# A change to a kernel

A Trainium2 kernel in raw Bass. Each change is traced through the code before it is run; then its result is given, and at the end why.

## The inputs

From the reference program:

~~~python
kernel_name = 'mk_adj_resnorm_d4_adj_r2_ce3f48'
~~~

The reference program's inputs, by name, type and shape:

~~~text
x: float32 [5120, 64]
adj: float32 [5120, 5120]
L0_gnn_W_u: float32 [64, 64]
L0_gnn_diag_u: float32 [2048]
L0_gnn_par_u: float32 [2]
L0_gnn_W_i: float32 [64, 64]
L0_gnn_diag_i: float32 [3072]
L0_gnn_par_i: float32 [2]
L0_gnn_ln_gamma: float32 [64]
L0_gnn_ln_beta: float32 [64]
L2_gnn_W: float32 [128, 64]
L2_gnn_b: float32 [64]
L3_gnn_weight: float32 [4, 64, 64]
L3_gnn_bias: float32 [64]
~~~

## The kernel

This version passes the check below. Parts that the changes do not touch are left out, as marked.

~~~python
from contextlib import ExitStack
import concourse.bass as bass
from concourse import mybir
F32 = mybir.dt.float32
ALU = mybir.AluOpType
ACT = mybir.ActivationFunctionType
AX = mybir.AxisListType
P = 128
LN_EPS = 1e-5
L2_EPS = 1e-12
def build(nc, x, adj, w_u, diag_u, par_u, w_i, diag_i, par_i, gamma, beta, l2_w, l2_b, l3_w, l3_b, out):
    N, F = x.shape
    BLK = 512
    NB = N // BLK
    TB = BLK // P
    NT = N // P
    UB = diag_u.shape[0] // BLK
    UT = UB * TB
    SWEEPS = 6
    HEAD = (0,) + (SWEEPS - 1) * (2,)
    SLOW_ENDS = (1, 2)
    QUICK_ENDS = (3, 4)
    REACH = 12
    HOLD, HELD = (3, 5), 3
    HT = TB // 2
    RING, NAT, NAT_FAR = 12, 6, 2
    SLOTS = 16
    BLOCKS = NB * NB
    COLUMN = NB // 2
    assert NB % 2 == 0 and RING >= NB + 2 and RING + NAT - NAT_FAR == SLOTS
    at_dram = nc.dram_tensor("a_transposed", [NB, NB, P, TB * BLK], F32, kind="Internal").ap()
# ... lines 32 to 35 left out
    with ctx:
        def sb(name, shape, dt=F32):
            return ctx.enter_context(nc.sbuf_tensor(name, shape, dt))
        def pb(name):
            return ctx.enter_context(nc.psum_tensor(name, [P, BLK], F32))
        def sem(name):
            return ctx.enter_context(nc.semaphore(name))
        blk = sb("blk", [P, SLOTS, TB, BLK])
        rows = sb("rows", [P, NT, F])
        part = sb("part", [P, N])
        row_part = sb("row_part", [P, NT, NB])
        inv_deg = sb("inv_deg", [P, NT])
        u_rows = sb("u_rows", [P, TB, F])
        u_turned = sb("u_turned", [P, BLK])
        x_turned = u_turned[0:F, :]
        ta, tb_, tc, centred = (sb(f"temp{k}", [P, TB, F]) for k in range(4))
        stats = sb("stats", [P, TB, nc.vector.BN_STATS_DIM])
        mean_var = sb("mean_var", [P, TB, nc.vector.BN_AGGR_DIM])
        row_sum = sb("row_sum", [P, TB])
        power_in = sb("power_in", [P, TB])
        power_out = sb("power_out", [P, TB])
        ident = sb("ident", [P, P])
        ident2 = sb("ident2", [P, F])
        w0 = sb("w0", [P, 2, F])
        first_copy = sb("first_copy", [P, 1])
        w2x = sb("w2x", [P, 2, F])
        w3x = sb("w3x", [P, 2, F])
        x_close = sb("x_close", [P, TB, F])
        twice = sb("twice", [P, 2, F])
        wide = sb("wide", [P, 2, 2, F])
        diag_flat = sb("diag_flat", [NT, P])
        diag = sb("diag", [P, NT])
        par = sb("par", [P, 2, 2])
        par_prod = sb("par_prod", [P, 2])
        vec = sb("vec", [P, 4, F])
        minus_half = sb("minus_half", [P, TB])
        with nc.sbuf_tensor("nat_far", [P, NAT_FAR, TB, BLK], F32) as nat_far, \
                nc.sbuf_tensor("e", [P, NT, F], F32) as e_rows:
            pass
        vectors = sb("vectors", [P, NT, 2, F])
        base = sb("base", [P, NT, F])
        ps_t = [pb(f"ps_turn{k}") for k in range(TB)]
        ps_u = [pb(f"ps_u{k}") for k in range(2)]
        ps_h = [pb(f"ps_h{k}") for k in range(2)]
        back_halves = [ps[:, :].rearrange("p (t h f) -> p t f h", t=TB, h=2) for ps in ps_u]
        ps_both = ps_u
        ps_own = [ps_h, [ps_u[0], ps_t[2]]]
        yw = [[ps_t[n][:, :].rearrange("p (t k f) -> p t k f", t=TB, k=2)[:, :, k, :] for k in range(2)]
              for n in range(2)]
        yw_wide = [ps_t[n][:, :].rearrange("p (t g) -> p t g", t=TB) for n in range(2)]
        y_halves = [ps_t[n][:, :].rearrange("p (t h f) -> p t f h", t=TB, h=2) for n in range(2)]
        ps_xt = ps_t[3]
        xw = [ps_t[2][:, 0:HT * P].rearrange("p (t f) -> p t f", t=HT),
              ps_t[3][:, HT * P:TB * P].rearrange("p (t f) -> p t f", t=HT)]
        x_in_turned = [u_turned[:, 0:HT * P], part[:, 0:HT * P]]
        xw_even = ps_u[1][:, 0:HT * F].rearrange("p (t f) -> p t f", t=HT)
        xw_odd = [ps[:, HT * P:HT * P + HT * F].rearrange("p (t f) -> p t f", t=HT) for ps in ps_h]
        consts_loaded = sem("consts_loaded")
        par_loaded = sem("par_loaded")
        weights_loaded = sem("weights_loaded")
# ... lines 96 to 110 left out
        u_ready = sem("u_ready")
# ... lines 112 to 114 left out
        multiplied = sem("multiplied")
        h_added = sem("h_added")
        last_h_done = sem("last_h_done")
        hy_ready = sem("hy_ready")
        raw_loaded = [sem(f"raw_loaded{k}") for k in range(SLOTS)]
        block_done = sem("block_done")
# ... lines 121 to 124 left out
        y_back = sem("y_back")
        y_used = sem("y_used")
        var_ready = sem("var_ready")
        pow_ready = sem("pow_ready")
        rows_ready = sem("rows_ready")
        out_ready = sem("out_ready")
        stored = sem("stored")
        block = ctx.enter_context(nc.Block())
        N_CONSTS, N_X_LOADS, N_WEIGHTS = 4, 3, 20
        N_ROOTS = 6 * NB
        BASES = (1, 2)
        def at(s, r):
            return NB - 1 - r if s % 2 == 0 else r
        BOTH, END, BEGIN = range(3)
        blocks = []
        after, mid, ahead = {}, {}, {}
        def then(what, s, r, where=None):
            after.setdefault(len(blocks), []).append((what, s, r))
            if where is not None:
                where.setdefault(len(blocks), []).append((what, s, r))
        for s in range(SWEEPS):
            head = HEAD[s]
# ... lines 147 to 156 left out
            else:
                def diagonal(rows):
                    for r in rows:
                        blocks.append((s, r, r, BEGIN))
                        then("keep", s, r)
# ... lines 162 to 165 left out
                for r in range(head + 1, NB):
                    blocks += [(s, r, q, BOTH) for q in range(r - 1)]
                    if r % 2 == 1 and head + 2 < r < NB - 1:
                        diagonal(late)
                        late = []
                    blocks += [(s, r, r - 1, BOTH)]
                    then("turn", s, r, mid)
                    late.append(r)
                diagonal(late[:-1])
            after_head = HEAD[s + 1]
            blocks += [(s + 1, r, q, END) for r in range(after_head, 1, -1) for q in range(1, r)]
            blocks += [(s, NB - 1, NB - 1, BEGIN)]
            then("keep", s, NB - 1)
            then("turn", s + 1, 0, mid)
            blocks += [(s + 1, r, 0, END) for r in range(after_head, 0, -1)]
            for r in range(1, after_head + 1):
                then("turn", s + 1, r, ahead if s + 1 < SWEEPS - 1 else mid)
        turn_at = {(s, r): b for b, events in after.items() for what, s, r in events if what == "turn"}
        for s in BASES:
            for r in range(NB):
                if r < 4:
                    b = turn_at[s, 4] + 1 + 2 * r
                elif r < NB - 2:
                    b = turn_at[s, r + 1] + 3
                elif r == NB - 2:
                    b = turn_at[s, NB - 1]
                else:
                    b = turn_at[s + 1, 0] - 1
# ... lines 194 to 202 left out
        def opens(b):
            return group[b] not in group[:b]
        def closes(b):
            return group[b] not in group[b + 1:]
        in_both = [(s, r) for s in range(1, SWEEPS - 1) for r in range(HEAD[s] + 1, NB)]
        def n_kept(s, r):
            return sum(k <= (s, r) for k in in_both)
        def nat_slot(n):
            return RING + n % NAT if n % NAT < NAT - NAT_FAR else None
        def nat(n):
            return nat_far[:, n % NAT - (NAT - NAT_FAR)] if nat_slot(n) is None else blk[:, nat_slot(n)]
# ... lines 214 to 216 left out
        for b, (s, r, q, which) in enumerate(blocks):
# ... lines 218 to 245 left out
        def raw(slot):
            return blk[:, slot]
        def half(k):
            return slice(k % 2 * F, (k % 2 + 1) * F)
        def y_parts(s, r):
            return slice(0, P) if s == SWEEPS - 1 or r <= HEAD[s] else half(s - 1)
        @block.sync
        def _(sp):
            for n in range(BLOCKS):
# ... lines 255 to 261 left out
                if n == 0:
                    sp.dma_start(rows[:, 0:4 * TB, :], x_rows[:, 0:4 * TB, :]).then_inc(x_first_loaded, 16)
                    sp.dma_start(par[:, 0, :], par_u.partition_broadcast(P)).then_inc(par_loaded, 16)
                    sp.dma_start(par[:, 1, :], par_i.partition_broadcast(P)).then_inc(par_loaded, 16)
                if n == 1:
                    sp.dma_start(rows[:, 4 * TB:NT, :], x_rows[:, 4 * TB:NT, :]).then_inc(x_loaded, 16)
                    for h in range(2):
                        sp.dma_start(w0[half(h), 1, :], w_i).then_inc(x_loaded, 16)
            n_there = [0] * RING
            def wait_stored(n):
                if n_there[n % RING] < n // RING + 1:
                    n_there[n % RING] = n // RING + 1
                    sp.wait_ge(at_stored[n % RING], 16 * n_there[n % RING])
            for (i, j), slot, b in loads:
# ... lines 276 to 278 left out
                if b >= 0:
                    sp.wait_ge(block_done, b + 1)
                elif slot < RING:
                    sp.wait_ge(multiplied, left_turned[slot] + 1)
# ... lines 283 to 295 left out
        def _(pool):
            nc.gpsimd.memset(ident[:, :], 0.0).then_inc(ident_ready, 1)
            pool.wait_ge(ident_ready, 1)
            nc.gpsimd.affine_select(out=ident[:, :], in_=ident[:, :], compare_op=ALU.not_equal, fill=1.0,
                                    base=0, pattern=[[-1, P]], channel_multiplier=1).then_inc(ident_ready, 1)
            with pool.Fori(0, N_ROOTS) as n:
                pool.wait_ge(var_ready, n + 1)
                nc.gpsimd.tensor_tensor(power_out[:, :], power_in[:, :], minus_half[:, :], ALU.pow)\
                    .then_inc(pow_ready, 1)
        @block.scalar
        def _(act):
            def const(dst, src, loaded=consts_loaded):
                act.dma_start(dst, src).then_inc(loaded, 16)
            const(diag_flat[0:UT, :], diag_u.rearrange("(t p) -> t p", p=P))
            const(diag_flat[UT:NT, :], diag_i.rearrange("(t p) -> t p", p=P))
            for h in range(2):
                const(w0[half(h), 0, :], w_u)
            act.wait_ge(ident_ready, 2)
            nc.scalar.activation(first_copy[:, :], ident[:, 0:1], ACT.Copy)
            def load_rows_of_l0():
                for k, v in enumerate((gamma, beta, l2_b, l3_b)):
                    const(vec[:, k, :], v.partition_broadcast(P), weights_loaded)
            def load_x_weights():
                for h in range(2):
                    const(w2x[half(h), 0, :], l2_w[0:F, :], weights_loaded)
                    const(w2x[half(h), 1, :], l2_w[F:2 * F, :], weights_loaded)
                    const(w3x[half(h), 0, :], l3_w[0], weights_loaded)
                    const(w3x[half(h), 1, :], l3_w[2], weights_loaded)
            def load_turn_weights():
                for h in range(2):
                    const(twice[half(h), 0, :], l2_w[F:2 * F, :], weights_loaded)
                    const(twice[half(h), 1, :], l3_w[3], weights_loaded)
                    for k in range(2):
                        const(wide[half(h), k, 1, :], l3_w[k + 1], weights_loaded)
            def store(n):
                j, i = divmod(n, NB)
                act.wait_ge(at_evacuated, TB * (n + 1))
                act.dma_start(at_dram[i, j], blk[:, n % RING].rearrange("p t n -> p (t n)"))\
                    .then_inc(at_stored[n % RING], 16)
# ... lines 335 to 352 left out
            def keep_own(b, s, r):
                act.wait_ge(block_done, b)
                act.wait_ge(y_back, NB * s + r + 1)
                i = at(s, r)
                parts = half(s - 1) if (s, r) in in_both else slice(0, P)
                nc.scalar.activation(part[parts, i * BLK:(i + 1) * BLK], ps_own[s == 0][r % 2][parts, :],
                                     ACT.Copy).then_inc(own_copied, 1)
# ... lines 360 to 375 left out
        def _(pe):
            pe.wait_ge(ident_ready, 2)
            def turn_diag():
                pe.wait_ge(consts_loaded, 16 * N_CONSTS)
                pe.matmul(ps_u[1][:, 0:NT], diag_flat[:, :], ident[0:NT, 0:NT], start=True, stop=True)\
                    .then_inc(diag_turned, 1)
            def turn_x_in(i):
                pe.wait_ge(x_first_loaded, 16)
                if i > 3:
                    pe.wait_ge(x_loaded, 16 * N_X_LOADS)
                if i > 1:
                    pe.wait_ge(xw_used, i - 1)
                for u in range(HT):
                    mm = pe.transpose(ps_h[i % 2][:, u * P:(u + 1) * P],
                                      rows[:, i * TB + 2 * u:i * TB + 2 * u + 2, :].rearrange("p t f -> p (t f)"),
                                      ident[:, :])
                mm.then_inc(xt_ready, 1)
            def times_w(i):
                pe.wait_ge(xt_copied, i + 1)
                if i > 0:
                    pe.wait_ge(xw_used, i)
                for t in range(TB):
                    xw_t = (xw_even if t % 2 == 0 else xw_odd[i % 2])[:, t // 2, :]
                    mm = pe.matmul(xw_t, x_in_turned[i % 2][half(t), t // 2 * P:(t // 2 + 1) * P],
                                   w0[half(t), int(i >= UB), :], start=True, stop=True)
                mm.then_inc(xw_ready, 1)
            def turn_block(n):
                pe.wait_ge(nat_loaded[n % NAT], 16 * (n // NAT + 1))
                for t in range(TB):
                    if n > 0:
                        pe.wait_ge(at_evacuated, TB * (n - 1) + t + 1)
                    for c in range(TB):
                        mm = pe.transpose(ps_t[t][:, c * P:(c + 1) * P], nat(n)[:, c, t * P:(t + 1) * P],
                                          ident[:, :])
                    mm.then_inc(turned, 1)
            def u_part(n):
                j, i = divmod(n, NB)
                pe.wait_ge(nat_loaded[n % NAT], 16 * (n // NAT + 1))
                if j == 0:
                    pe.wait_ge(e_ready, i + 1)
                elif j > 1 and i == 0:
                    pe.wait_ge(u_ready, j - 1)
                for c in range(TB):
                    mm = pe.matmul(ps_u[j % 2][half(c), :], e_rows[:, i * TB + c, :], nat(n)[:, c, :],
                                   start=i == 0 and c < 2, stop=i == NB - 1 and c >= TB - 2)
                mm.then_inc(u_added, 1)
            def u_turn_back(j):
                pe.wait_ge(u_copied, j + 1)
                for t in range(TB):
                    mm = pe.transpose(ps_u[j % 2][:, t * P:(t + 1) * P], u_turned[:, t * P:(t + 1) * P], ident[:, :])
                mm.then_inc(u_back, 1)
            def h_part(n):
                pe.wait_ge(u_ready, n // NB + 1)
                pe.wait_ge(at_evacuated, TB * (n + 1))
                if n > 1:
                    pe.wait_ge(h_added, n - 1)
                for t in range(TB):
                    mm = pe.matmul(ps_h[n % 2][half(t), :], u_rows[:, t, :], blk[:, n % RING, t, :],
                                   start=t < 2, stop=t >= TB - 2)
                mm.then_inc(multiplied, 1)
            turn_block(0)
            turn_diag()
# ... lines 438 to 453 left out
            for p in range(COLUMN, BLOCKS // 2):
                u_part(2 * p)
                u_part(2 * p + 1)
                if p % COLUMN == 0:
                    u_turn_back(p // COLUMN - 1)
                turn_block(2 * p)
                turn_block(2 * p + 1)
                h_part(2 * p - NB)
                h_part(2 * p + 1 - NB)
            u_turn_back(NB - 1)
            pe.wait_ge(u_ready, NB)
            as_it_is = ident2[:, :]
            TURN = (None, as_it_is, twice[:, 0, :], wide[:, 0].rearrange("p k f -> p (k f)"),
                    wide[:, 1].rearrange("p k f -> p (k f)"), twice[:, 1, :])
            def turn(s, r):
                i, n = at(s, r), NB * s + r
                if r > 0:
                    pe.wait_ge(y_added, (NB - 1) * (s - 1) + r)
                else:
                    pe.wait_ge(own_copied, NB * s)
                    if n_kept(s - 1, NB - 1) > 0:
                        pe.wait_ge(own_added, n_kept(s - 1, NB - 1))
                pe.wait_ge(y_used, n - 1)
                if s == 1:
                    for t in range(TB):
                        mm = pe.transpose(ps_t[n % 2][:, t * P:(t + 1) * P],
                                          part[:, i * BLK + t * P:i * BLK + (t + 1) * P], ident[:, :])
                    mm.then_inc(y_back, 1)
                    return
                dst = yw_wide[n % 2] if s in (3, 4) else yw[n % 2][0]
                for t in range(TB):
                    mm = pe.matmul(dst[:, t, :], part[:, i * BLK + t * P:i * BLK + (t + 1) * P],
                                   TURN[s], start=True, stop=True)
                mm.then_inc(y_back, 1)
            def turn_x(s, r):
                m = NB * (s - BASES[0]) + r
                pe.wait_ge(x_closed, m + 1)
                if m > 0:
                    pe.wait_ge(xt_copied, NB * s + r)
                    pe.wait_ge(xw_used, NB * s + r)
                else:
                    pe.wait_ge(own_copied, NB)
                for u in range(HT):
                    mm = pe.transpose(ps_xt[:, u * P:(u + 1) * P],
                                      x_close[:, 2 * u:2 * u + 2, :].rearrange("p t f -> p (t f)"), ident[:, :])
                mm.then_inc(xt_ready, 1)
            def times_x(s, r):
                pe.wait_ge(xt_copied, NB * s + r + 1)
                weights = w2x[:, :, :].rearrange("p k f -> p (k f)") if s == 1 else w3x[:, 0, :]
                for t in range(TB):
                    mm = pe.matmul(xw[t % 2][:, t // 2, 0:(2 if s == 1 else 1) * F],
                                   u_turned[half(t), t // 2 * P:(t // 2 + 1) * P],
                                   weights[half(t)], start=True, stop=True)
                mm.then_inc(xw_ready, 1)
            DO = {"turn": turn, "turn_x": turn_x, "times_x": times_x}
            def multiply_block(b):
                for what, s, r in ahead.get(b, ()):
                    DO[what](s, r)
                s, r, q, which = blocks[b]
                if load_no[span_of[b]] > 0:
                    pe.wait_ge(raw_loaded[slot_of[span_of[b]]], 16 * load_no[span_of[b]])
                if which != BEGIN:
                    pe.wait_ge(rows_ready, NB * s - q)
                if which != END:
                    pe.wait_ge(rows_ready, NB * s + q + 1)
                start, stop = opens(b), closes(b)
                if start and group[b][0] == "own":
                    if NB * s + r > 1:
                        pe.wait_ge(own_copied, NB * s + r - 1)
                        n_added = n_kept(s, r - 2) if r > 1 else n_kept(s - 1, NB - 2 + r)
                        if n_added > 0:
                            pe.wait_ge(own_added, n_added)
                elif start:
                    ps, pr = (s, r - 2) if r > 2 else (s - 1, NB - (2 if r == 2 else 1))
                    if ps > 0:
                        pe.wait_ge(y_added, (NB - 1) * (ps - 1) + pr)
                        if n_kept(ps, pr) > 0:
                            pe.wait_ge(kept, n_kept(ps, pr))
                    elif r == 2:
                        pe.wait_ge(own_copied, NB - 1)
                bank = ps_own[s == 0][r % 2] if which == BEGIN else ps_both[r % 2]
                tiles = raw(slot_of[span_of[b]])
                for t in range(TB):
                    if t == HT:
                        for what, s_then, r_then in mid.get(b, ()):
                            DO[what](s_then, r_then)
                    vs = vectors[:, at(s, q) * TB + t]
                    first, last = start and t == 0, stop and t == TB - 1
                    if which == BOTH:
                        left, acc = vs.rearrange("p h f -> p (h f)"), bank[:, :]
                    else:
                        k = s - 1 if which == END else s
                        left = vs[:, k % 2, :]
                        acc = bank[half(t), :]
                        first, last = start and t < 2, stop and t >= TB - 2
                    mm = pe.matmul(acc, left, tiles[:, t, :], start=first, stop=last)
                mm.then_inc(block_done, 1)
            def last_h_part(e):
                if e < 2:
                    pe.wait_ge(h_added, BLOCKS - NB + e - 1)
                else:
                    pe.wait_ge(hy_ready, e - 1)
                for t in range(TB):
                    mm = pe.matmul(ps_h[e % 2][half(t), :], u_rows[:, t, :],
                                   blk[:, (BLOCKS - 1 - e) % RING, t, :],
                                   start=t < 2, stop=t >= TB - 2)
                mm.then_inc(last_h_done, 1)
            row_0 = [[b for b in range(len(blocks)) if blocks[b][0] == 0 and blocks[b][1] == r]
                     for r in range(NB - 2)]
            pe.wait_ge(at_evacuated, TB * BLOCKS)
            last_h_part(0)
            for e in range(NB):
                i = NB - 1 - e
                pe.wait_ge(hy_ready, e + 1)
                if e > 1:
                    pe.wait_ge(y_used, e - 1)
                for t in range(TB):
                    mm = pe.transpose(ps_t[e % 2][:, t * P:(t + 1) * P],
                                      part[:, i * BLK + t * P:i * BLK + (t + 1) * P], ident[:, :])
                mm.then_inc(y_back, 1)
                for k in range(1 if e == 0 else e + 2, min(e + 3, NB)):
                    last_h_part(k)
                for b in row_0[e - 1] if 1 <= e <= NB - 2 else ():
                    multiply_block(b)
            for b in range(len(row_0) * (len(row_0) + 1) // 2, len(blocks)):
                multiply_block(b)
            for what, s, r in mid.get(len(blocks), ()):
                DO[what](s, r)
        @block.vector
        def _(dve):
            V = nc.vector
# ... lines 585 to 593 left out
            dve.drain()
            def by_pairs(t):
                return t[:, :, :].rearrange("p (t k) f -> p k t f", k=2)
            def copy_x_in(i):
                dve.wait_ge(xt_ready, i + 1)
                if i > 1:
                    dve.wait_ge(xw_ready, i - 1)
                V.tensor_copy(x_in_turned[i % 2], ps_h[i % 2][:, 0:HT * P]).then_inc(xt_copied, 1)
            def make_e(i):
                tiles = slice(i * TB, (i + 1) * TB)
                dve.wait_ge(xw_ready, i + 1)
                diag_i = diag[:, tiles].rearrange("p (t k) -> p k t", k=2)
                for k in range(2):
                    V.tensor_tensor(by_pairs(ta)[:, k], (xw_even, xw_odd[i % 2])[k],
                                    diag_i[:, k].unsqueeze(2).broadcast_to([P, HT, F]), ALU.mult)
                dve.drain().then_inc(xw_used, 1)
                V.tensor_tensor(e_rows[:, tiles, :], rows[:, tiles, :], ta[:, :, :], ALU.add).then_inc(e_ready, 1)
                dve.drain()
            def add_h(n):
                cols = slice(n % NB * BLK, (n % NB + 1) * BLK)
                dve.wait_ge(multiplied, n + 1)
                if n < NB:
                    V.tensor_copy(part[:, cols], ps_h[n % 2][:, :]).then_inc(h_added, 1)
                else:
                    V.tensor_tensor(part[:, cols], part[:, cols], ps_h[n % 2][:, :], ALU.add)\
                        .then_inc(h_added, 1)
            def copy_u(j):
                dve.wait_ge(u_added, NB * (j + 1))
                V.tensor_copy(u_turned[:, :], ps_u[j % 2][:, :]).then_inc(u_copied, 1)
            def copy_u_rows(j):
                dve.wait_ge(u_back, j + 1)
                V.reduce_sum(u_rows[:, :, :], back_halves[j % 2], AX.X).then_inc(u_ready, 1)
            def sum_rows(n):
                j, i = divmod(n, NB)
                dve.wait_ge(nat_loaded[n % NAT], 16 * (n // NAT + 1))
                V.reduce_sum(row_part[:, i * TB:(i + 1) * TB, j], nat(n), AX.X).then_inc(nat_summed, 1)
            copy_x_in(0)
            copy_x_in(1)
            make_e(0)
            make_e(1)
            for p in range(COLUMN):
                later = [i for i in (2 * p + 2, 2 * p + 3) if i < NB]
                sum_rows(2 * p)
# ... lines 637 to 642 left out
            for p in range(COLUMN, BLOCKS // 2):
                sum_rows(2 * p)
                sum_rows(2 * p + 1)
                if p % COLUMN == 0:
                    copy_u_rows(p // COLUMN - 1)
                if p % COLUMN == COLUMN - 1:
                    copy_u(p // COLUMN)
                add_h(2 * p - NB)
                add_h(2 * p + 1 - NB)
            copy_u_rows(NB - 1)
            roots = [0]
            def ask_root():
                dve.drain().then_inc(var_ready, 1)
                roots[0] += 1
                return roots[0]
            def over_rows(v):
                return v.unsqueeze(2).broadcast_to([P, TB, F])
            def vec_rows(k):
                return vec[:, k, :].unsqueeze(1).broadcast_to([P, TB, F])
            def rows_of(t, i):
                return t[:, i * TB:(i + 1) * TB]
            def vectors_of(k, i):
                return rows_of(vectors, i)[:, :, k % 2, :]
            def moments(src):
                for t in range(TB):
                    V.bn_stats(stats[:, t, :], src[:, t, :])
                dve.drain()
                for t in range(TB):
                    V.bn_aggr(mean_var[:, t, :], stats[:, t, :])
                dve.drain()
            def norm(src, dst, meanwhile=None):
                moments(src)
                V.tensor_scalar(power_in[:, :], mean_var[:, :, 1], LN_EPS, None, ALU.add)
                asked = ask_root()
                V.tensor_tensor(centred[:, :, :], src[:, :, :], over_rows(mean_var[:, :, 0]), ALU.subtract)
                dve.drain()
                if meanwhile is not None:
                    meanwhile()
                dve.wait_ge(pow_ready, asked)
                V.tensor_tensor(dst, centred[:, :, :], over_rows(power_out[:, :]), ALU.mult)
            def times_plus(dst, left, by_row, right):
                for t in range(TB):
                    V.scalar_tensor_tensor(out=dst[:, t, :], in0=left[:, t, :], scalar=by_row[:, t:t + 1],
                                           in1=right[:, t, :], op0=ALU.mult, op1=ALU.add)
            def end_l0(i, n, meanwhile=None, soon=None):
                x_i = rows_of(rows, i)
                dve.wait_ge(y_back, n + 1)
                V.reduce_sum(ta[:, :, :], y_halves[n % 2], AX.X)
                dve.drain().then_inc(y_used, 1)
                moments(ta)
                V.tensor_scalar(power_in[:, :], mean_var[:, :, 1], LN_EPS, None, ALU.add)
                asked = ask_root()
                for t in range(TB):
                    V.scalar_tensor_tensor(out=tb_[:, t, :], in0=ta[:, t, :], scalar=mean_var[:, t, 0:1],
                                           in1=vec[:, 0, :], op0=ALU.subtract, op1=ALU.mult)
                V.scalar_tensor_tensor(out=x_i, in0=x_i, scalar=2.0, in1=vec_rows(1), op0=ALU.mult, op1=ALU.add)
                dve.drain()
                dve.wait_ge(pow_ready, asked)
                times_plus(ta, tb_, power_out, x_i)
                dve.drain()
                norm(ta, vectors_of(0, i), meanwhile)
                dve.drain().then_inc(rows_ready, 1)
            def end_l1(i, n, meanwhile=None, soon=None):
                x_i = vectors_of(0, i)
                V.tensor_scalar(tb_[:, :, :], x_i, 0.9, 1.0, ALU.mult, ALU.add)
                dve.wait_ge(y_back, n + 1)
                V.reduce_sum(tc[:, :, :], y_halves[n % 2], AX.X)
                dve.drain().then_inc(y_used, 1)
                V.scalar_tensor_tensor(out=ta[:, :, :], in0=tc[:, :, :], scalar=0.01, in1=x_i,
                                       op0=ALU.mult, op1=ALU.mult)
# ... lines 713 to 721 left out
            def base_l2(i, n):
                dve.wait_ge(xw_ready, n + 1)
                deg_i = rows_of(inv_deg, i).rearrange("p (t k) -> p k t", k=2)
                for k in range(2):
                    V.tensor_tensor(by_pairs(ta)[:, k], xw[k][:, :, F:2 * F],
                                    deg_i[:, k].unsqueeze(2).broadcast_to([P, HT, F]), ALU.mult)
                    V.tensor_tensor(by_pairs(tb_)[:, k], xw[k][:, :, 0:F],
                                    vec[:, 2, :].unsqueeze(1).broadcast_to([P, HT, F]), ALU.add)
                dve.drain().then_inc(xw_used, 1)
                V.tensor_tensor(rows_of(base, i), ta[:, :, :], tb_[:, :, :], ALU.add)
                dve.drain()
            def end_l2(i, n, meanwhile=None, soon=None):
                x_i = vectors_of(1, i)
                dve.wait_ge(y_back, n + 1)
                times_plus(tb_, yw[n % 2][0], rows_of(inv_deg, i), rows_of(base, i))
                dve.drain().then_inc(y_used, 1)
                V.scalar_tensor_tensor(out=ta[:, :, :], in0=tb_[:, :, :], scalar=0.0, in1=tb_[:, :, :],
                                       op0=ALU.max, op1=ALU.mult)
# ... lines 740 to 750 left out
                dve.wait_ge(pow_ready, asked)
                times_plus(tb_, tc, power_out, x_i)
                dve.drain()
                norm(tb_, vectors_of(2, i))
                dve.drain().then_inc(rows_ready, 1)
            def base_l3(i, n):
                dve.wait_ge(xw_ready, n + 1)
                for k in range(2):
                    V.tensor_tensor(by_pairs(ta)[:, k], xw[k][:, :, 0:F],
                                    vec[:, 3, :].unsqueeze(1).broadcast_to([P, HT, F]), ALU.add)
                dve.drain().then_inc(xw_used, 1)
                V.tensor_tensor(rows_of(base, i), ta[:, :, :], vectors_of(2, i), ALU.add)
                dve.drain()
            def end_t1(i, n, meanwhile=None, soon=None):
                dve.wait_ge(y_back, n + 1)
                V.tensor_copy(vectors_of(3, i), yw[n % 2][0]).then_inc(rows_ready, 1)
                V.tensor_tensor(rows_of(base, i), yw[n % 2][1], rows_of(base, i), ALU.add)
                dve.drain().then_inc(y_used, 1)
            def end_t2(i, n, meanwhile=None, soon=None):
                total = rows_of(base, i)
                dve.wait_ge(y_back, n + 1)
                V.scalar_tensor_tensor(out=vectors_of(4, i), in0=yw[n % 2][0], scalar=2.0, in1=vectors_of(2, i),
                                       op0=ALU.mult, op1=ALU.subtract).then_inc(rows_ready, 1)
                V.scalar_tensor_tensor(out=total, in0=yw[n % 2][1], scalar=2.0, in1=total,
                                       op0=ALU.mult, op1=ALU.add)
                dve.drain().then_inc(y_used, 1)
            def end_l3(i, n, meanwhile=None, soon=None):
                dve.wait_ge(y_back, n + 1)
                V.scalar_tensor_tensor(out=ta[:, :, :], in0=yw[n % 2][0], scalar=2.0, in1=rows_of(base, i),
                                       op0=ALU.mult, op1=ALU.add)
                dve.drain().then_inc(y_used, 1)
                norm(ta, rows_of(rows, i), meanwhile)
                dve.drain().then_inc(out_ready, 1)
            ENDS = (None, end_l1, end_l2, end_t1, end_t2, end_l3)
            def add_last_h(e):
                cols = slice((NB - 1 - e) * BLK, (NB - e) * BLK)
                dve.wait_ge(last_h_done, e + 1)
                V.tensor_tensor(part[:, cols], part[:, cols], ps_h[e % 2][:, :], ALU.add)
                dve.drain().then_inc(hy_ready, 1)
            def add_ahead(e):
                for k in range(1 if e == 0 else e + 2, min(e + 3, NB)):
                    add_last_h(k)
            add_last_h(0)
            dve.wait_ge(weights_loaded, 16 * N_WEIGHTS)
            for e in range(NB):
                end_l0(NB - 1 - e, e, lambda: add_ahead(e))
            V.reduce_sum(inv_deg[:, :], row_part[:, :, :], AX.X)
            V.tensor_tensor(w3x[:, 0, :], w3x[:, 0, :], w3x[:, 1, :], ALU.subtract)
            V.tensor_tensor(wide[:, 0, 1, :], wide[:, 0, 1, :], twice[:, 1, :], ALU.subtract)
            for k in range(2):
                V.tensor_copy(wide[:, k, 0, :], ident2[:, :])
            dve.drain()
            V.tensor_scalar(inv_deg[:, :], inv_deg[:, :], 1.0, 1.0, ALU.add, ALU.max)
            dve.drain()
            V.reciprocal(inv_deg[:, :], inv_deg[:, :])
            dve.drain()
            def add_y(s, r):
                i = at(s, r)
                if r <= HEAD[s]:
                    dve.wait_ge(block_done, turn_at[s, 1])
                else:
                    dve.wait_ge(block_done, turn_at[s, r])
                dve.wait_ge(own_copied, NB * s - r)
                if n_kept(s - 1, NB - 1 - r) > 0:
                    dve.wait_ge(own_added, n_kept(s - 1, NB - 1 - r))
                cols, parts = slice(i * BLK, (i + 1) * BLK), y_parts(s, r)
                V.tensor_tensor(part[parts, cols], part[parts, cols], ps_both[r % 2][parts, :], ALU.add)\
                    .then_inc(y_added, 1)
            keep_at = {(s, r): b for b, events in after.items() for what, s, r in events if what == "keep"}
            def keep_both(s, r):
                cols, parts = slice(at(s, r) * BLK, (at(s, r) + 1) * BLK), half(s)
                dve.wait_ge(y_back, NB * s + r + 1)
                V.tensor_copy(part[parts, cols], ps_both[r % 2][parts, :]).then_inc(kept, 1)
            def add_own(s, r):
                cols, parts = slice(at(s, r) * BLK, (at(s, r) + 1) * BLK), half(s)
                dve.wait_ge(kept, n_kept(s, r))
                dve.wait_ge(block_done, keep_at[s, r])
                V.tensor_tensor(part[parts, cols], part[parts, cols], ps_own[0][r % 2][parts, :], ALU.add)\
                    .then_inc(own_added, 1)
            for b in sorted(after):
                for what, s, r in after[b]:
                    i, n = at(s, r), NB * s + r
                    if what == "keep" and (s, r) in in_both and not (s in SLOW_ENDS and r == NB - 3):
                        add_own(s, r)
                    if what == "base":
                        (base_l2 if s == 1 else base_l3)(i, n)
                    if what == "turn":
                        early = range(1, HEAD[s] + 1)
                        def first_rows():
                            for k in early:
                                add_y(s, k)
                        if r > 0 and r not in early:
                            add_y(s, r)
                        if r == 0 and s in QUICK_ENDS:
                            ENDS[s](i, n)
                            first_rows()
                        elif r == 0 and s == SWEEPS - 1:
                            first_rows()
                            ENDS[s](i, n)
                        elif r == NB - 1 and s in SLOW_ENDS:
                            ENDS[s](i, n, soon=lambda: add_own(s, r - 2))
                        else:
                            ENDS[s](i, n, first_rows if r == 0 else None)
                        if (s, r) in in_both:
                            keep_both(s, r)
_INS = ["x", "adj", "L0_gnn_W_u", "L0_gnn_diag_u", "L0_gnn_par_u", "L0_gnn_W_i", "L0_gnn_diag_i", "L0_gnn_par_i",
        "L0_gnn_ln_gamma", "L0_gnn_ln_beta", "L2_gnn_W", "L2_gnn_b", "L3_gnn_weight", "L3_gnn_bias"]
def kernel(**inputs):
# ... lines 859 to 863 left out
    for name in _INS:
        a = np.ascontiguousarray(inputs[name])
        arrays[f"in_{name}"] = a
        args.append(nc.dram_tensor(f"in_{name}", a.shape, mybir.dt.from_np(a.dtype), kind="ExternalInput").ap())
    out = nc.dram_tensor("out_0", arrays["in_x"].shape, F32, kind="ExternalOutput").ap()
# ... lines 869 to 872 left out
~~~

## The check

Each version is built for the chip and then run in the instruction-level simulator with its race detector on. The run must end, and the outputs must be finite and agree with the reference within bounds. A version can fail by a data race, a semaphore race, a deadlock, NaN or inf, wrong values, a read of memory that it has not written, or a refusal by the build. The simulator fills memory that was never written with NaN and refuses most reads of bytes that still belong to an earlier tile.

## Change 1, to the kernel above

~~~diff
--- before.py
+++ after.py
@@ -59,8 +59,9 @@
         w0 = sb("w0", [P, 2, F])
         first_copy = sb("first_copy", [P, 1])
         w2x = sb("w2x", [P, 2, F])
-        w3x = sb("w3x", [P, 2, F])
+        w3x = sb("w3x", [P, 3, F])
         x_close = sb("x_close", [P, TB, F])
+        u_last = x_close
         twice = sb("twice", [P, 2, F])
         wide = sb("wide", [P, 2, 2, F])
         diag_flat = sb("diag_flat", [NT, P])
@@ -79,6 +80,7 @@
         ps_h = [pb(f"ps_h{k}") for k in range(2)]
         back_halves = [ps[:, :].rearrange("p (t h f) -> p t f h", t=TB, h=2) for ps in ps_u]
         ps_both = ps_u
+        ps_last_h = ps_h + [ps_u[1], ps_t[3]]
         ps_own = [ps_h, [ps_u[0], ps_t[2]]]
         yw = [[ps_t[n][:, :].rearrange("p (t k f) -> p t k f", t=TB, k=2)[:, :, k, :] for k in range(2)]
               for n in range(2)]
@@ -130,7 +132,7 @@
         out_ready = sem("out_ready")
         stored = sem("stored")
         block = ctx.enter_context(nc.Block())
-        N_CONSTS, N_X_LOADS, N_WEIGHTS = 4, 3, 20
+        N_CONSTS, N_X_LOADS, N_WEIGHTS = 4, 3, 22
         N_ROOTS = 6 * NB
         BASES = (1, 2)
         def at(s, r):
@@ -173,11 +175,13 @@
                     late.append(r)
                 diagonal(late[:-1])
             after_head = HEAD[s + 1]
-            blocks += [(s + 1, r, q, END) for r in range(after_head, 1, -1) for q in range(1, r)]
+            second = [(s + 1, r, q, END) for r in range(after_head, 1, -1) for q in range(1, r)]
+            blocks += [] if s in (0,) else second
             blocks += [(s, NB - 1, NB - 1, BEGIN)]
             then("keep", s, NB - 1)
             then("turn", s + 1, 0, mid)
-            blocks += [(s + 1, r, 0, END) for r in range(after_head, 0, -1)]
+            blocks += [(s + 1, r, 0, END) for r in range(1, after_head + 1)]
+            blocks += second if s in (0,) else []
             for r in range(1, after_head + 1):
                 then("turn", s + 1, r, ahead if s + 1 < SWEEPS - 1 else mid)
         turn_at = {(s, r): b for b, events in after.items() for what, s, r in events if what == "turn"}
@@ -320,7 +324,8 @@
                     const(w2x[half(h), 0, :], l2_w[0:F, :], weights_loaded)
                     const(w2x[half(h), 1, :], l2_w[F:2 * F, :], weights_loaded)
                     const(w3x[half(h), 0, :], l3_w[0], weights_loaded)
-                    const(w3x[half(h), 1, :], l3_w[2], weights_loaded)
+                    const(w3x[half(h), 1, :], l3_w[3], weights_loaded)
+                    const(w3x[half(h), 2, :], l3_w[2], weights_loaded)
             def load_turn_weights():
                 for h in range(2):
                     const(twice[half(h), 0, :], l2_w[F:2 * F, :], weights_loaded)
@@ -458,13 +463,14 @@
                     u_turn_back(p // COLUMN - 1)
                 turn_block(2 * p)
                 turn_block(2 * p + 1)
+                if p == BLOCKS // 2 - 1:
+                    u_turn_back(NB - 1)
                 h_part(2 * p - NB)
                 h_part(2 * p + 1 - NB)
-            u_turn_back(NB - 1)
             pe.wait_ge(u_ready, NB)
             as_it_is = ident2[:, :]
             TURN = (None, as_it_is, twice[:, 0, :], wide[:, 0].rearrange("p k f -> p (k f)"),
-                    wide[:, 1].rearrange("p k f -> p (k f)"), twice[:, 1, :])
+                    wide[:, 1].rearrange("p k f -> p (k f)"), None)
             def turn(s, r):
                 i, n = at(s, r), NB * s + r
                 if r > 0:
@@ -474,7 +480,7 @@
                     if n_kept(s - 1, NB - 1) > 0:
                         pe.wait_ge(own_added, n_kept(s - 1, NB - 1))
                 pe.wait_ge(y_used, n - 1)
-                if s == 1:
+                if s in (1, SWEEPS - 1):
                     for t in range(TB):
                         mm = pe.transpose(ps_t[n % 2][:, t * P:(t + 1) * P],
                                           part[:, i * BLK + t * P:i * BLK + (t + 1) * P], ident[:, :])
@@ -499,9 +505,9 @@
                 mm.then_inc(xt_ready, 1)
             def times_x(s, r):
                 pe.wait_ge(xt_copied, NB * s + r + 1)
-                weights = w2x[:, :, :].rearrange("p k f -> p (k f)") if s == 1 else w3x[:, 0, :]
-                for t in range(TB):
-                    mm = pe.matmul(xw[t % 2][:, t // 2, 0:(2 if s == 1 else 1) * F],
+                weights = (w2x if s == 1 else w3x)[:, 0:2, :].rearrange("p k f -> p (k f)")
+                for t in range(TB):
+                    mm = pe.matmul(xw[t % 2][:, t // 2, :],
                                    u_turned[half(t), t // 2 * P:(t // 2 + 1) * P],
                                    weights[half(t)], start=True, stop=True)
                 mm.then_inc(xw_ready, 1)
@@ -551,10 +557,10 @@
             def last_h_part(e):
                 if e < 2:
                     pe.wait_ge(h_added, BLOCKS - NB + e - 1)
-                else:
-                    pe.wait_ge(hy_ready, e - 1)
-                for t in range(TB):
-                    mm = pe.matmul(ps_h[e % 2][half(t), :], u_rows[:, t, :],
+                elif e >= len(ps_last_h):
+                    pe.wait_ge(hy_ready, e - len(ps_last_h) + 1)
+                for t in range(TB):
+                    mm = pe.matmul(ps_last_h[e % len(ps_last_h)][half(t), :], u_last[:, t, :],
                                    blk[:, (BLOCKS - 1 - e) % RING, t, :],
                                    start=t < 2, stop=t >= TB - 2)
                 mm.then_inc(last_h_done, 1)
@@ -571,7 +577,7 @@
                     mm = pe.transpose(ps_t[e % 2][:, t * P:(t + 1) * P],
                                       part[:, i * BLK + t * P:i * BLK + (t + 1) * P], ident[:, :])
                 mm.then_inc(y_back, 1)
-                for k in range(1 if e == 0 else e + 2, min(e + 3, NB)):
+                for k in range(1 if e == 0 else e + 4, min(e + 5, NB)):
                     last_h_part(k)
                 for b in row_0[e - 1] if 1 <= e <= NB - 2 else ():
                     multiply_block(b)
@@ -622,11 +628,17 @@
                 V.tensor_copy(u_turned[:, :], ps_u[j % 2][:, :]).then_inc(u_copied, 1)
             def copy_u_rows(j):
                 dve.wait_ge(u_back, j + 1)
-                V.reduce_sum(u_rows[:, :, :], back_halves[j % 2], AX.X).then_inc(u_ready, 1)
+                V.reduce_sum((u_rows if j < NB - 1 else u_last)[:, :, :], back_halves[j % 2], AX.X).then_inc(u_ready, 1)
             def sum_rows(n):
                 j, i = divmod(n, NB)
                 dve.wait_ge(nat_loaded[n % NAT], 16 * (n // NAT + 1))
                 V.reduce_sum(row_part[:, i * TB:(i + 1) * TB, j], nat(n), AX.X).then_inc(nat_summed, 1)
+            def double_x(i):
+                dve.wait_ge(weights_loaded, 16 * N_WEIGHTS)
+                x_i = rows[:, i * TB:(i + 1) * TB, :]
+                V.scalar_tensor_tensor(out=x_i, in0=x_i, scalar=2.0,
+                                       in1=vec[:, 1, :].unsqueeze(1).broadcast_to([P, TB, F]),
+                                       op0=ALU.mult, op1=ALU.add)
             copy_x_in(0)
             copy_x_in(1)
             make_e(0)
@@ -647,9 +659,12 @@
                     copy_u_rows(p // COLUMN - 1)
                 if p % COLUMN == COLUMN - 1:
                     copy_u(p // COLUMN)
+                if p == BLOCKS // 2 - 1:
+                    copy_u_rows(NB - 1)
                 add_h(2 * p - NB)
                 add_h(2 * p + 1 - NB)
-            copy_u_rows(NB - 1)
+                if 0 <= p - 3 * COLUMN < NB:
+                    double_x(p - 3 * COLUMN)
             roots = [0]
             def ask_root():
                 dve.drain().then_inc(var_ready, 1)
@@ -695,7 +710,6 @@
                 for t in range(TB):
                     V.scalar_tensor_tensor(out=tb_[:, t, :], in0=ta[:, t, :], scalar=mean_var[:, t, 0:1],
                                            in1=vec[:, 0, :], op0=ALU.subtract, op1=ALU.mult)
-                V.scalar_tensor_tensor(out=x_i, in0=x_i, scalar=2.0, in1=vec_rows(1), op0=ALU.mult, op1=ALU.add)
                 dve.drain()
                 dve.wait_ge(pow_ready, asked)
                 times_plus(ta, tb_, power_out, x_i)
@@ -758,6 +772,7 @@
                 for k in range(2):
                     V.tensor_tensor(by_pairs(ta)[:, k], xw[k][:, :, 0:F],
                                     vec[:, 3, :].unsqueeze(1).broadcast_to([P, HT, F]), ALU.add)
+                    V.tensor_copy(by_pairs(rows_of(rows, i))[:, k], xw[k][:, :, F:2 * F])
                 dve.drain().then_inc(xw_used, 1)
                 V.tensor_tensor(rows_of(base, i), ta[:, :, :], vectors_of(2, i), ALU.add)
                 dve.drain()
@@ -769,45 +784,48 @@
             def end_t2(i, n, meanwhile=None, soon=None):
                 total = rows_of(base, i)
                 dve.wait_ge(y_back, n + 1)
-                V.scalar_tensor_tensor(out=vectors_of(4, i), in0=yw[n % 2][0], scalar=2.0, in1=vectors_of(2, i),
+                V.scalar_tensor_tensor(out=vectors_of(4, i), in0=yw[n % 2][0], scalar=2.0, in1=rows_of(rows, i),
                                        op0=ALU.mult, op1=ALU.subtract).then_inc(rows_ready, 1)
                 V.scalar_tensor_tensor(out=total, in0=yw[n % 2][1], scalar=2.0, in1=total,
                                        op0=ALU.mult, op1=ALU.add)
                 dve.drain().then_inc(y_used, 1)
             def end_l3(i, n, meanwhile=None, soon=None):
                 dve.wait_ge(y_back, n + 1)
-                V.scalar_tensor_tensor(out=ta[:, :, :], in0=yw[n % 2][0], scalar=2.0, in1=rows_of(base, i),
+                V.reduce_sum(tc[:, :, :], y_halves[n % 2], AX.X)
+                dve.drain().then_inc(y_used, 1)
+                V.scalar_tensor_tensor(out=ta[:, :, :], in0=tc[:, :, :], scalar=2.0, in1=rows_of(base, i),
                                        op0=ALU.mult, op1=ALU.add)
-                dve.drain().then_inc(y_used, 1)
+                dve.drain()
                 norm(ta, rows_of(rows, i), meanwhile)
                 dve.drain().then_inc(out_ready, 1)
             ENDS = (None, end_l1, end_l2, end_t1, end_t2, end_l3)
             def add_last_h(e):
                 cols = slice((NB - 1 - e) * BLK, (NB - e) * BLK)
                 dve.wait_ge(last_h_done, e + 1)
-                V.tensor_tensor(part[:, cols], part[:, cols], ps_h[e % 2][:, :], ALU.add)
+                V.tensor_tensor(part[:, cols], part[:, cols], ps_last_h[e % len(ps_last_h)][:, :], ALU.add)
                 dve.drain().then_inc(hy_ready, 1)
             def add_ahead(e):
                 for k in range(1 if e == 0 else e + 2, min(e + 3, NB)):
                     add_last_h(k)
             add_last_h(0)
-            dve.wait_ge(weights_loaded, 16 * N_WEIGHTS)
             for e in range(NB):
                 end_l0(NB - 1 - e, e, lambda: add_ahead(e))
             V.reduce_sum(inv_deg[:, :], row_part[:, :, :], AX.X)
-            V.tensor_tensor(w3x[:, 0, :], w3x[:, 0, :], w3x[:, 1, :], ALU.subtract)
+            V.tensor_tensor(w3x[:, 0, :], w3x[:, 0, :], w3x[:, 2, :], ALU.subtract)
             V.tensor_tensor(wide[:, 0, 1, :], wide[:, 0, 1, :], twice[:, 1, :], ALU.subtract)
-            for k in range(2):
-                V.tensor_copy(wide[:, k, 0, :], ident2[:, :])
+            V.tensor_copy(wide[:, 0, 0, :], ident2[:, :])
+            V.tensor_copy(wide[:, 1, 0, :], twice[:, 1, :])
             dve.drain()
             V.tensor_scalar(inv_deg[:, :], inv_deg[:, :], 1.0, 1.0, ALU.add, ALU.max)
             dve.drain()
             V.reciprocal(inv_deg[:, :], inv_deg[:, :])
             dve.drain()
+            head_at = {(s, r): b + 1 for b, (s, r, q, which) in enumerate(blocks)
+                       if which == END and r <= HEAD[s] and closes(b)}
             def add_y(s, r):
                 i = at(s, r)
                 if r <= HEAD[s]:
-                    dve.wait_ge(block_done, turn_at[s, 1])
+                    dve.wait_ge(block_done, head_at[s, r])
                 else:
                     dve.wait_ge(block_done, turn_at[s, r])
                 dve.wait_ge(own_copied, NB * s - r)
@@ -827,6 +845,7 @@
                 dve.wait_ge(block_done, keep_at[s, r])
                 V.tensor_tensor(part[parts, cols], part[parts, cols], ps_own[0][r % 2][parts, :], ALU.add)\
                     .then_inc(own_added, 1)
+            done_early = [(SWEEPS - 1, 3), (SWEEPS - 1, 4)]
             for b in sorted(after):
                 for what, s, r in after[b]:
                     i, n = at(s, r), NB * s + r
@@ -839,7 +858,7 @@
                         def first_rows():
                             for k in early:
                                 add_y(s, k)
-                        if r > 0 and r not in early:
+                        if r > 0 and r not in early and (s, r) not in done_early:
                             add_y(s, r)
                         if r == 0 and s in QUICK_ENDS:
                             ENDS[s](i, n)
@@ -849,6 +868,11 @@
                             ENDS[s](i, n)
                         elif r == NB - 1 and s in SLOW_ENDS:
                             ENDS[s](i, n, soon=lambda: add_own(s, r - 2))
+                        elif s == SWEEPS - 1 and r == 2:
+                            add_y(s, 3)
+                            ENDS[s](i, n)
+                        elif s == SWEEPS - 1 and r == 3:
+                            ENDS[s](i, n, lambda: add_y(SWEEPS - 1, 4))
                         else:
                             ENDS[s](i, n, first_rows if r == 0 else None)
                         if (s, r) in in_both:
~~~

### Trace

1. The diff in order.
 - `w3x` grows to [P,3,F], and `u_last = x_close` names existing bytes.
 - `ps_last_h` is ps_h0, ps_h1, ps_u[1], ps_t[3].
 - `N_WEIGHTS` becomes 22.
 - The tail of each sweep's block list is reordered.
 - `w3x` gets one more load per half.
 - `u_turn_back(NB-1)` and `copy_u_rows(NB-1)` move into the last p.
 - `TURN[5]` is None, and sweep 5 transposes like sweep 1.
 - `times_x` writes width 2F in both sweeps.
 - `last_h_part` uses four banks and `u_last`, and is issued two further ahead.
 - `double_x` moves the doubling of `rows`, and the weights wait with it.
 - `base_l3` also fills `rows`; `end_t2` reads it; `end_l3` sums halves.
 - `wide` is rebuilt.
 - `add_y` waits on `head_at`; the `add_y` of (5,3) and (5,4) come earlier.

2. Sizes. `half` with two halves in P gives F=64. The assert gives NB ≤ 10; NB=8 fits the 4*TB split of `rows`, so COLUMN=4 and BLOCKS=64. `w3x` grows by 256 bytes per partition. At NB=8 the sum is blk 131072, vectors and base 24576, part 16384, rows 8192, and about 15300 for the rest: some 195500 bytes, below the 208 KiB the Trainium skill's SBUF page gives as usable. Room remains.

3. Weight count. vec has 4 loads, w2x 2×2, w3x 2×3, twice 2×2, wide 2×2. The total is 4+4+6+4+4=22, as the constant says.

4. Can the weights wait inside `double_x` hang? It first runs at p=12, i=0, and last at p=19, i=7. The ACT lines that call the three load functions are left out, so their place among the stores is not visible. The printed lines show no cycle; this stays a residual risk.

5. Is `rows` free at p=12? PE reads it in `turn_x_in`, and DVE has passed `xt_ready` in every `copy_x_in` before `make_e`; `make_e` itself is earlier on DVE and ends in `dve.drain()`. Eight calls cover all eight i. `end_l0` reads `x_i` after several drains. The formula, 2x+beta, is unchanged.

6. Last p=31. PE runs `u_part(62)`, `u_part(63)`, `turn_block` twice, then `u_turn_back(7)` with `u_copied` ≥ 8. DVE runs `sum_rows`, then `copy_u(7)` on `u_added` ≥ 64, then `copy_u_rows(7)` on `u_back` ≥ 8, then `add_h(54)`. PE gives `u_back` before `h_part(54)`, so neither blocks the other. Does `copy_u_rows(7)` overwrite `u_rows` under `h_part(54)` and `h_part(55)`? It writes `u_last`, a different buffer, so no. `last_h_part` reads `u_last` after `pe.wait_ge(u_ready, NB)`.

7. Could x_close be overwritten while `u_last` is in use? Its writer lies in unprinted lines; its reader `turn_x` starts in sweep 1. Sweep 1 results need `y_back` of `turn(1,0)`, which PE issues after every `last_h_part`, and matmuls complete in program order per the Trainium skill's TensorE page. For a writer that closes the sweep-1 rows the order holds.

8. Banks of the last h parts. e=0 waits `h_added` 55 (bank of `h_part(54)`) and e=1 waits 56. e=2 uses ps_u[1], freed by `u_ready` 8. e=3 uses ps_t[3], freed by `at_evacuated` 256. k=4 waits `hy_ready` 1, k=5 waits 2, k=6 waits 3, k=7 waits 4: each is the `add_last_h` of the same bank. PE issues 1..4 at loop e=0, 5 at 1, 6 at 2, 7 at 3, and none at 4. DVE adds 1,2 and then e+2, all available.

9. Does a sweep-0 block write ps_u[1] at loop e=2, while `last_h_part(6)` lies there? The count `len(row_0) * (len(row_0) + 1) // 2` gives r+1 blocks per row. Sweep 0 has no earlier vectors, and a non-own group at s=0, r=2 would wait `own_copied` 7. So its groups are own ones, in ps_u[0] or ps_t[2]. ps_u[1] is first rewritten by (1,1,0,END), after PE has waited `hy_ready` 8. ps_t[3] is next used by `turn_x`, later still.

10. Block order. After s=0: (0,7,7), (1,1,0), (1,2,0), (1,2,1). Group (1,1) opens ps_u[1]. Group (1,2) opens ps_u[0] after `own_copied` 7, the copy of (0,6). `turn(1,0)` sits mid in (1,1,0) and waits `own_copied` 8, whose copy needs only (0,7,7). For s ≥ 1, (s+1,2,1) opens, then BEGIN, (1,0), and (2,0) closes; the banks of r=1 and r=2 differ, so no start clears the other group's bits. `base` positions use `turn_at`, unchanged for those sweeps.

11. `head_at[s,1]` is one past (s,1,0), `head_at[s,2]` one past the closing block of row 2. DVE reads each bank only once its group is closed; reuse by r=3 waits `y_added` of (s,1). No PE write to ps_u[1] lies between.

12. Early adds in sweep 5. At the turn (5,2) event, `add_y(5,3)` waits for row 3's blocks. PE's `turn(5,2)` needs `y_used` 41, already given by `end_l3` of n=40; group (5,3) needs `y_added` of (5,1), given. `turn(5,3)` needs `y_used` 42, also given. `add_y(5,4)` in `meanwhile` needs group (5,4), which opens on `y_added` of (5,2). The count order 1,2,3,4,5 is kept, so no cycle arises.

13. Arithmetic. The old values were T2 = 2·L·T1 − x, followed by 2·L·T2·W3. Now `wide[:,1]` is [W3, W2], so yw0 = (L·T1)W3 and `rows` = xW3, giving `vectors_of(4)` = T2·W3. Sweep 5 then needs a plain transpose and a sum of the halves, which `y_halves` makes. W0−W2 uses `w3x[:,2]`, loaded with l3_w[2]. `wide[:,0,1]` is still W1−W3.

14. `times_x` at s=2 writes [P,128] pieces: ps_t[2] columns 0..255 and ps_t[3] columns 256..511, clear of ps_xt's 0..255. `base_l3` copies F:2F before `xw_used`, one PSUM input per instruction, as the Trainium skill's PSUM page requires. `rows` is read in sweep 4 and overwritten for output only in sweep 5. In `end_l3`, tc is drained before use and ta before `norm`.

15. Weighing. No printed line leads to a fault. The riskiest new access is `last_h_part(6)` into ps_u[1]; `pe.wait_ge(hy_ready, e - len(ps_last_h) + 1)` protects its reuse and the loop's `hy_ready` waits its release. The unseen issue point of the weight loads remains a modest hang risk. The forecast is that the version passes.

Verdict before the run: it passes the check (chance of passing: 83 in 100).

### Result

The version failed with a data race.

~~~text
RaceCondition: Single-core race (core 0)
READ(part) without proper synchronization with prior op WRITE(part) which is DVE instruction #265, but this READ is only synchronized with DVE instructions through #264.
Prior Instruction I-9415 : DVE TensorTensor wait:S[multiplied]>=90 out=[dt.float32@part_set+4608:[[5120, 128], [1, 512]]] in=[dt.float32@part_set+4608:[[5120, 128], [1, 512]], dt.float32@ps_h1_set:[[512, 128], [1, 512]]] op=AluOpType.add  update:S[h_added]++1
Current Instruction I-9417 : DVE TensorTensor wait:S[last_h_done]>=1 out=[dt.float32@part_set+4608:[[5120, 128], [1, 512]]] in=[dt.float32@part_set+4608:[[5120, 128], [1, 512]], dt.float32@ps_h0_set:[[512, 128], [1, 512]]] op=AluOpType.add 
~~~

## Trying a fix

The message puts `NB` at 10. The prior write waits `multiplied` 90, so it is `add_h(89)`, on columns 4608 to 5119 of `part`; the current read is `add_last_h(0)` on the same columns. It waits only `last_h_done` 1. PE gives that after `last_h_part(0)`, whose `h_added` wait is 89 and covers `add_h(88)`, DVE #264, not #265. Before, `copy_u_rows(NB - 1)` followed `add_h(89)`, so PE's `pe.wait_ge(u_ready, NB)` also ordered `add_h(89)`. Moving that call ahead of the two `add_h` calls removed this ordering. The repair must complete `add_h(89)` before the read. A drain before `add_last_h(0)` does so on DVE and keeps PE's early start. `last_h_part(1)` already waits 90, and later parts follow it, so no other `add_last_h` has this slip.

~~~diff
--- before.py
+++ after.py
@@ -808,4 +808,5 @@
                 for k in range(1 if e == 0 else e + 2, min(e + 3, NB)):
                     add_last_h(k)
+            dve.drain()
             add_last_h(0)
             for e in range(NB):
~~~

The drain completes `add_h(89)` before `add_last_h(0)` reads its columns, as drains elsewhere in this program order dependent DVE work. It waits on nothing from PE and changes no count, bank or space total, so it adds no deadlock. What remains is a fault the race hid: the reuse of `x_close`, whose writer is in left-out lines, or the reordered heads and early adds of sweep 5. The printed waits for those appear sufficient at `NB` 10. Chance of passing: 86 in 100.

The patched version passed the check.

The run confirms that the unordered pair on `part` was the only fault this check reports, and shows none of the feared faults in `x_close` and sweep 5, as far as this check sees; the writer of `x_close` is in left-out lines, and the patched version was not run on a chip. The drain cures the fault and keeps the whole change. It gives up only the overlap of `add_h(89)` with the next DVE read, which the data forbids anyway. Making `last_h_part(0)` wait `h_added` 90 would also serve.

## Why change 1 failed

The deciding rule, from the message, is that queue order alone does not cover a DVE read after a DVE write. Before the change a round trip through PE supplied the order: the `u_ready` increment that followed the adds, then `last_h_done`.

The Trainium skill's VectorE page agrees that such a pair needs a semaphore or other separation. Its measured stale reads are of a statistic and of a tile's tail. This pair was not run on a chip, so whether it would read stale data there is not shown.

The trace in hindsight. Step 8 went wrong. It wrote "e=0 waits `h_added` 55 (bank of `h_part(54)`)" and used the count only for PSUM banks. It never asked who last wrote the `part` columns that `add_last_h(0)` reads. Even with its NB = 8, 55 increments end at `add_h(54)`, while `add_h(55)` writes block 7, the block `add_last_h(0)` reads. Step 6 handled the moved `copy_u_rows` only for `u_rows`, for `u_last` and for deadlock. It did not list the order that its `u_ready` had carried for the adds formerly ahead of it. Those printed lines showed the gap for any NB.

Step 2 took NB = 8 without support; the message gives 10. So `double_x` runs at p = 15 to 24 and k runs to 9, and the other counts that later steps take from NB = 8 shift likewise. The space sum was also too small: vectors, base, part, rows and row_part grow, which brings the total near the limit and called for an addition in bytes. Step 15's claim that no printed line leads to a fault was false.

To carry over. When an instruction that increments a semaphore is moved ahead of other accesses on its engine, check which of those accesses its increment used to cover, and recount the remaining waits against the next access that conflicts with each, whichever engine makes it, the same engine included.
